# A change to a kernel

A Trainium2 kernel in Tile for eight cores. Each change is traced through the code before it is run; then its result is given, and at the end why.

## The inputs

From the reference program:

~~~python
kernel_name = 'mk_prb_d1_jaxref_r8_5c60a5'
~~~

The reference program's inputs, by name, type and shape, before any split over the cores:

~~~text
L0_attn_x: bfloat16 [16, 256, 128]
L0_attn_Wq: bfloat16 [128, 128]
L0_attn_bq: bfloat16 [128]
L0_attn_Wk: bfloat16 [128, 128]
L0_attn_bk: bfloat16 [128]
L0_attn_Wv: bfloat16 [128, 128]
L0_attn_bv: bfloat16 [128]
L0_attn_Wo: bfloat16 [128, 128]
L0_attn_bo: bfloat16 [128]
L0_attn_R: bfloat16 [8, 8]
L0_ffn_router_w: bfloat16 [8, 128]
L0_ffn_w1: bfloat16 [8, 512, 128]
L0_ffn_b1: bfloat16 [8, 512]
L0_ffn_w2: bfloat16 [8, 128, 512]
L0_ffn_b2: bfloat16 [8, 128]
~~~

## The kernel

This version passes the check below.

~~~python
import math
from concourse import mybir
BF = mybir.dt.bfloat16
F32 = mybir.dt.float32
U32 = mybir.dt.uint32
AF = mybir.ActivationFunctionType
ALU = mybir.AluOpType
AX = mybir.AxisListType
ET = mybir.EngineType
E, NT, C = 8, 4, 128
MESH = ("core_a", "core_b", "hbm")
AG = "R p f -> S p R f"
def input_shard_spec():
    return {
        "L0_attn_x": (MESH, None, None),
        "L0_ffn_w1": (MESH, None, None),
        "L0_ffn_b1": (MESH, None),
        "L0_ffn_w2": (MESH, None, None),
    }
def kernel(tc, ins, outs):
    nc = tc.nc
    with tc.sbuf_pool(name="const", bufs=1) as cp, tc.sbuf_pool(name="work", bufs=1) as wp, \
            tc.sbuf_pool(name="hp", bufs=18) as hp, \
            tc.psum_pool(name="at", bufs=2) as atp, tc.psum_pool(name="hq", bufs=3) as hqp, \
            tc.psum_pool(name="yp", bufs=3) as yp:
        with tc.manual_schedule(engines={ET.PE, ET.Activation, ET.DVE, ET.Pool, ET.SP}):
            body(tc, nc, ins, outs, cp, wp, hp, atp, hqp, yp)
def body(tc, nc, ins, outs, cp, wp, hp, atp, hqp, yp):
    x = ins["L0_attn_x"]
    W = [ins["L0_attn_W" + s] for s in "qkvo"]
    bq, bk, bv, bo = (ins["L0_attn_b" + s] for s in "qkvo")
    R = ins["L0_attn_R"]
    rw = ins["L0_ffn_router_w"]
    w1, b1, w2, b2 = (ins["L0_ffn_" + s] for s in ("w1", "b1", "w2", "b2"))
    out = outs[0]
    D = C - 1
    nc.scalar.preload_act_table_set("natural_log_exp_and_others")
    x_sb = cp.tile([128, NT, C], BF, name="x_sb")
    w1n = cp.tile([128, 4, C], BF, name="w1n")
    w2n = cp.tile([128, 512], BF, name="w2n")
    wn = cp.tile([128, 4, C], BF, name="wn")
    b1n = cp.tile([128, 4], BF, name="b1n")
    rw_sb = cp.tile([E, C], BF, name="rw_sb")
    w1f = cp.tile([128, 4, C], BF, name="w1f")
    wf = cp.tile([128, 3, C], BF, name="wf")
    bG = cp.tile([128, NT, C], BF, name="bG")
    rr = cp.tile([128, 8], BF, name="rr")
    nc.sync.dma_start(out=x_sb[:, 0:2, :], in_=x[0, :, :].rearrange("(p j) c -> p j c", j=2))
    nc.scalar.dma_start(out=w1n[:], in_=w1[0, :, :].rearrange("(p j) c -> p j c", j=4))
    nc.sync.dma_start(out=x_sb[:, 2:4, :], in_=x[1, :, :].rearrange("(j p) c -> p j c", j=2))
    nc.scalar.dma_start(out=wn[:, 0, :], in_=W[0][:, :])
    nc.sync.dma_start(out=wn[:, 1, :], in_=W[1][:, :])
    nc.sync.dma_start(out=rw_sb[:], in_=rw[:, :])
    nc.sync.dma_start(out=rr[:], in_=R[:, :].rearrange("(o d) m -> o d m", o=1).broadcast_to([16, 8, 8]))
    nc.sync.dma_start(out=w2n[:], in_=w2[0, :, :])
    nc.sync.dma_start(out=wn[:, 2, :], in_=W[2][:, :])
    ones = cp.tile([128, 128], BF, name="ones")
    nc.vector.memset(ones[:], 1.0)
    nc.gpsimd.dma_start(out=b1n[:], in_=b1[0, :].rearrange("(p j) -> p j", j=4))
    ident = cp.tile([128, 128], BF, name="ident")
    nc.gpsimd.affine_select(out=ident[:], in_=ones[:], compare_op=ALU.is_equal, fill=0.0, base=0, pattern=[[-1, 128]], channel_multiplier=1)
    bqkv = cp.tile([128, 3], BF, name="bqkv")
    for k, bb in enumerate((bq, bk, bv)):
        nc.gpsimd.dma_start(out=bqkv[:, k:k + 1], in_=bb[:].rearrange("(p o) -> p o", o=1))
    warm = cp.tile([128, 512], BF, name="warm")
    nc.vector.memset(warm[:], 1.0)
    eps = cp.tile([128, 1], F32, name="eps")
    nc.vector.memset(eps[:], 1e-5)
    eps8 = cp.tile([128, 1], F32, name="eps8")
    nc.vector.memset(eps8[:], 1e-8)
    xn = wp.tile([128, NT, C], BF, name="xn")
    nc.vector.memset(xn[:, :, D:C], 1.0)
    gateb = wp.tile([128, NT, 32], BF, name="gateb")
    nc.vector.memset(gateb[:], 0.0)
    nc.vector.memset(gateb[:, :, 8:9], 1.0)
    nc.vector.memset(bG[:], 0.0)
    nc.sync.dma_start(out=wn[:, 3, :], in_=W[3][:, :])
    for t in range(NT):
        nc.sync.dma_start(out=bG[t * 32:t * 32 + 8, t, :], in_=b2[:, :])
        nc.sync.dma_start(out=bG[t * 32 + 8:t * 32 + 9, t, :], in_=bo[:].rearrange("(o c) -> o c", o=1))
    w1o = wp.tile([128, 512], BF, name="w1o")
    w1a = [wp.tile([128, E, 256], BF, name="w1a%d" % k) for k in range(2)]
    w2a = wp.tile([128, E, 512], BF, name="w2a")
    every0 = [wp.tile([64, 8, 256], BF, name="every0%d" % k) for k in range(2)]
    every2 = wp.tile([64, 8, 256], BF, name="every2")
    every3 = [wp.tile([32, 8, 256], BF, name="every3%d" % k) for k in range(2)]
    with tc.collective(replica_groups=[list(range(8))], shared_outs=[w1a[0][:], w1a[1][:], w2a[:], every0[0][:], every0[1][:], every2[:], every3[0][:], every3[1][:]], sems=8) as cc:
        bd = cp.tile([128, 16, 8], BF, name="bd")
        def warmup(n, cols=512):
            ps = atp.tile([128, 512], F32, name="wps", tag="at")
            for _ in range(n):
                nc.tensor.matmul(ps[:, 0:cols], lhsT=ones[:], rhs=warm[:, 0:cols], start=True, stop=True)
        warmup(4)
        def tr(ps, srcs, at=0):
            for i, s in enumerate(srcs):
                nc.tensor.transpose(ps[:, at + i * 128:at + (i + 1) * 128], s, ident[:])
        def tps(pool, tag):
            return pool.tile([128, 1024], BF, name="tps", tag=tag)
        xT = wp.tile([128, 512], BF, name="xT")
        xnT = wp.tile([128, 512], BF, name="xnT")
        warmup(4, 128)
        st = wp.tile([128, NT, 6], F32, name="st")
        mv = wp.tile([128, NT, 2], F32, name="mv")
        rstd = wp.tile([128, NT, 1], F32, name="rstd")
        lnv = wp.tile([128, NT, 1], F32, name="lnv")
        for t in range(2):
            nc.vector.bn_stats(st[:, t, :], x_sb[:, t, :])
        for t in range(2):
            nc.vector.bn_aggr(mv[:, t, :], st[:, t, :])
        def gather(k, dst, src, pat=AG):
            inc = cc.remote_dma_broadcast_einops(dst, src, remote_sem=cc.sems[k], repeat=pat, **({} if pat is AG else {"sizes": {"j": 2}}))
            cc.wait_inc(cc.sems[k], inc, acquire=[dst])
        nc.vector.tensor_tensor(w1f[:, 0:2, 0:D], w1n[:, 0:2, D:C].broadcast_to([128, 2, D]), w1n[:, 0:2, 0:D], ALU.subtract)
        nc.vector.tensor_scalar(w1f[:, :, D:C], b1n[:].rearrange("p (j o) -> p j o", o=1), -1.0, None, ALU.mult)
        nc.scalar.activation(lnv[:, 0:2, :], mv[:, 0:2, 1:2], AF.Ln, bias=eps[:])
        nc.scalar.activation(w1f[:, 2, 0:D], w1n[:, 2, 0:D], AF.Identity, bias=w1n[:, 2, D:C], scale=-1.0)
        nc.scalar.activation(rstd[:, 0:2, :], lnv[:, 0:2, :], AF.Exp, scale=-0.5)
        nc.gpsimd.tensor_tensor(w1f[:, 3, 0:D], w1n[:, 3, D:C].broadcast_to([128, D]), w1n[:, 3, 0:D], ALU.subtract)
        ps1 = [tps(hqp, "h"), tps(hqp, "h")]
        for k in range(2):
            tr(ps1[k], [w1f[:, 2 * k + j, :] for j in range(2)])
        psx = tps(yp, "y")
        tr(psx, [x_sb[:, t, :] for t in range(NT)])
        nc.scalar.copy(w1o[:, 0:256], ps1[0][:, 0:256])
        gather(0, w1a[0][:], w1o[:, 0:256])
        nc.scalar.copy(w1o[:, 256:512], ps1[1][:, 0:256])
        gather(1, w1a[1][:], w1o[:, 256:512])
        nc.gpsimd.affine_select(out=bd[:], in_=ones[:].rearrange("p (h m) -> p h m", m=8), compare_op=ALU.is_ge, fill=0.0, base=0, pattern=[[-8, 16], [0, 8]], channel_multiplier=1)
        nc.gpsimd.affine_select(out=bd[:], in_=bd[:], compare_op=ALU.is_ge, fill=0.0, base=7, pattern=[[8, 16], [0, 8]], channel_multiplier=-1)
        bdf = bd[:].rearrange("p h m -> p (h m)")
        warmup(4, 128)
        for t in range(2, 4):
            nc.vector.bn_stats(st[:, t, :], x_sb[:, t, :])
        for t in range(2, 4):
            nc.vector.bn_aggr(mv[:, t, :], st[:, t, :])
        nc.scalar.activation(lnv[:, 2:4, :], mv[:, 2:4, 1:2], AF.Ln, bias=eps[:])
        nc.scalar.activation(rstd[:, 2:4, :], lnv[:, 2:4, :], AF.Exp, scale=-0.5)
        def fold(a, b):
            nc.vector.tensor_tensor(wf[:, a:b, 0:D], wn[:, a:b, 0:D], wn[:, a:b, D:C].broadcast_to([128, b - a, D]), ALU.subtract)
            nc.vector.tensor_copy(wf[:, a:b, D:C], bqkv[:, a:b].rearrange("p (k o) -> p k o", o=1))
        def normalize(t):
            nc.vector.tensor_scalar(xn[:, t, 0:D], x_sb[:, t, 0:D], mv[:, t, 0:1], rstd[:, t, :], ALU.subtract, ALU.mult)
        fold(0, 2)
        for t in range(NT):
            normalize(t)
        fold(2, 3)
        bdr = cp.tile([128, 16, 8], BF, name="bdr")
        nc.gpsimd.tensor_mul(bdr[:], bd[:], rr[:].rearrange("p (o m) -> p o m", o=1).broadcast_to([128, 16, 8]))
        bdrf = bdr[:].rearrange("p h m -> p (h m)")
        bdneg = cp.tile([128, 128], BF, name="bdneg")
        nc.gpsimd.tensor_scalar(bdneg[:], bdf, -0.5, None, ALU.mult)
        isq = 1.0 / math.sqrt(8.0)
        wT = cp.tile([128, 264], BF, name="wT")
        wqT, wkT, rwT = wT[:, 0:128], wT[:, 128:256], wT[:, 256:264]
        ps5 = tps(atp, "at")
        nc.tensor.transpose(ps5[:, 256:264], rw_sb[:], ident[0:8, 0:8])
        tr(ps5, [wf[:, 0, :], wf[:, 1, :]])
        nc.scalar.copy(wT[:], ps5[:, 0:264])
        ps4 = tps(atp, "at")
        tr(ps4, [xn[:, 0, :], xn[:, 1, :]])
        nc.scalar.copy(xnT[:, 0:256], ps4[:, 0:256])
        ps4 = tps(hqp, "h")
        tr(ps4, [xn[:, 2, :], xn[:, 3, :]])
        nc.vector.tensor_copy(xnT[:, 256:512], ps4[:, 0:256])
        nc.scalar.copy(xT[:], psx[:, 0:512])
        t2 = [wp.tile([128, 512], BF, name="t2%d" % b) for b in range(2)]
        def squares(b):
            ps = atp.tile([128, 512], F32, name="pskq", tag="at")
            for k, wt in enumerate((wkT, wqT)):
                nc.tensor.matmul(ps[:, k * 256:(k + 1) * 256], lhsT=wt, rhs=xnT[:, b * 256:(b + 1) * 256], start=True, stop=True)
            nc.scalar.activation(t2[b][:], ps[:], AF.Square, scale=isq)
        squares(0)
        w2v = w2n[:].rearrange("c (p j) -> c j p", j=4)
        ps2 = tps(hqp, "h")
        tr(ps2, [w2v[:, j, :] for j in range(4)])
        w2w = wp.tile([128, 768], BF, name="w2w")
        w2o, woT, wvT = w2w[:, 0:512], w2w[:, 512:640], w2w[:, 640:768]
        iota8 = cp.tile([128, NT, 2, E], U32, name="iota8")
        nc.gpsimd.iota(iota8[:].rearrange("p t k e -> p (t k) e"), pattern=[[0, 2 * NT], [1, E]], base=0, channel_multiplier=0)
        nc.vector.tensor_copy(w2o, ps2[:, 0:512])
        gather(2, w2a[:], w2o)
        lgs = wp.tile([128, NT + 1, E], F32, name="lgs")
        lg = yp.tile([128, 512], F32, name="lg", tag="y")
        for t in range(NT):
            nc.tensor.matmul(lg[:, t * 8:t * 8 + 8], lhsT=xT[:, t * 128:(t + 1) * 128], rhs=rwT, start=True, stop=True)
        nc.tensor.matmul(lg[:, 32:40], lhsT=ones[:], rhs=rwT, start=True, stop=True)
        nc.vector.tensor_copy(lgs[:].rearrange("p t e -> p (t e)"), lg[:, 0:40])
        bc = [128, NT, E]
        lo = wp.tile([128, NT, E], F32, name="lo")
        nc.gpsimd.tensor_tensor(lo[:], lgs[:, NT:NT + 1, :].broadcast_to(bc), mv[:, :, 0:1].broadcast_to(bc), ALU.mult)
        nc.gpsimd.tensor_tensor(lo[:], lgs[:, 0:NT, :], lo[:], ALU.subtract)
        nc.gpsimd.tensor_tensor(lo[:], lo[:], rstd[:].broadcast_to(bc), ALU.mult)
        squares(1)
        wR = cp.tile([128, 2, 128], BF, name="wR")
        wrp = yp.tile([128, 512], F32, name="wrp", tag="y")
        for k in range(2):
            nc.tensor.matmul(wrp[:, k * 128:(k + 1) * 128], lhsT=wf[:, k, :], rhs=bdrf, start=True, stop=True)
        nc.vector.tensor_scalar(wR[:].rearrange("p a b -> p (a b)"), wrp[:, 0:256], isq, None, ALU.mult)
        hs = {}
        DV = (12, 15) + tuple(range(17, 32, 2))
        xb = wp.tile([128, 2, C], F32, name="xb")
        gB = wp.tile([128, 2, E, 128], BF, name="gB")
        xg = wp.tile([128, 2, E, 128], BF, name="xg")
        ysum = {}
        gd = nc.dram_tensor("gate_rows", [2, E, 128], BF, kind="Internal")
        acc = wp.tile([128, NT, C], F32, name="acc")
        mine = wp.tile([128, NT, C], BF, name="mine")
        units = [(e, t) for e in range(E) for t in (0, 1)] + [(e, 2) for e in range(E)] + [(e, 3) for e in range(E)]
        halves = [(e, 0) for e in range(5)] + [(e, 1) for e in range(5)] + [(e, k) for e in range(5, E) for k in range(2)]
        state = {"h": 0, "y": 0}
        def h_next(eng=None):
            i = state["h"]
            state["h"] += 1
            early = i < 12 and i % 2
            ps = (yp if early else hqp).tile([128, 512], F32, name="hps", tag="y" if early else "h")
            h = hp.tile([128, 512], BF, name="h", tag="hs")
            if i < 16:
                e, k = halves[i]
                for j in range(2):
                    nc.tensor.matmul(ps[:, j * 256:(j + 1) * 256], lhsT=w1a[k][:, e, j * 128:(j + 1) * 128], rhs=xnT[:, 0:256], start=True, stop=True)
                for t in range(2):
                    hs[e, t, k] = [h[:, j * 256 + t * 128:j * 256 + t * 128 + 128] for j in range(2)]
            else:
                e, t = units[i]
                for j in range(4):
                    js = slice(j * 128, (j + 1) * 128)
                    nc.tensor.matmul(ps[:, js], lhsT=w1a[j // 2][:, e, j % 2 * 128:j % 2 * 128 + 128], rhs=xg[:, t - 2, e, :], start=True, stop=True)
                for k in range(2):
                    hs[e, t, k] = [h[:, (2 * k + j) * 128:(2 * k + j + 1) * 128] for j in range(2)]
            eng = eng or ("v" if i in DV else "s")
            if eng == "s":
                nc.scalar.activation(h[:], ps[:], AF.Relu, scale=-1.0)
            else:
                nc.vector.tensor_scalar(h[:], ps[:], -1.0, 0.0, ALU.mult, ALU.max)
        ak = atp.tile([128, 512], F32, name="ak", tag="at")
        def kproj(b):
            for j in range(2):
                t = 2 * b + j
                sl = slice(t * 128, (t + 1) * 128)
                nc.tensor.matmul(ak[:, sl], lhsT=xnT[:, sl], rhs=wR[:, 1, :], start=True, stop=False)
                nc.tensor.matmul(ak[:, sl], lhsT=t2[b][:, j * 128:(j + 1) * 128], rhs=bdneg[:], start=False, stop=True)
        h_next("v")
        h_next("s")
        kproj(0)
        top = wp.tile([128, NT, 8], F32, name="top")
        tix = wp.tile([128, NT, 8], U32, name="tix")
        for t in range(NT):
            nc.vector.max(top[:, t, :], lo[:, t, :])
        for t in range(NT):
            nc.vector.max_index(tix[:, t, :], top[:, t, :], lo[:, t, :])
        pe_ = wp.tile([128, NT, E], F32, name="pe_")
        nc.gpsimd.tensor_tensor(pe_[:], lo[:], top[:, :, 0:1].broadcast_to(bc), ALU.subtract)
        ps5 = tps(hqp, "h")
        tr(ps5, [wn[:, 3, :], wf[:, 2, :]])
        nc.vector.tensor_copy(w2w[:, 512:768], ps5[:, 0:256])
        msk2 = wp.tile([128, NT, 2, E], F32, name="msk2")
        nc.vector.tensor_tensor(msk2[:], iota8[:], tix[:, :, 0:2].rearrange("p t (k o) -> p t k o", o=1).broadcast_to([128, NT, 2, E]), ALU.is_equal)
        msk = wp.tile([128, NT, E], F32, name="msk")
        nc.gpsimd.tensor_tensor(msk[:], msk2[:, :, 0, :], msk2[:, :, 1, :], ALU.add)
        h_next("v")
        kproj(1)
        kp = wp.tile([128, 512], BF, name="kp")
        nc.scalar.activation(kp[:], ak[:], AF.Exp)
        nc.scalar.activation(pe_[:], pe_[:], AF.Exp)
        aq = atp.tile([128, 512], F32, name="aq", tag="at")
        for b in range(2):
            sl = slice(b * 256, (b + 1) * 256)
            nc.tensor.matmul(aq[:, sl], lhsT=wR[:, 0, :], rhs=xnT[:, sl], start=True, stop=False)
            nc.tensor.matmul(aq[:, sl], lhsT=bdneg[:], rhs=t2[b][:, 256:512], start=False, stop=True)
        qp = wp.tile([128, 512], BF, name="qp")
        gate = wp.tile([128, NT, E], F32, name="gate")
        ssum = wp.tile([128, NT], F32, name="ssum")
        den = wp.tile([128, NT, 1], F32, name="den")
        denf = den[:].rearrange("p t o -> p (t o)")
        pm = wp.tile([128, NT, E], F32, name="pm")
        nc.gpsimd.tensor_tensor(pm[:], pe_[:], msk[:], ALU.mult)
        nc.vector.reduce_sum(ssum[:], pe_[:], AX.X)
        h_next("s")
        h_next("s")
        nc.vector.reduce_sum(denf, pm[:], AX.X)
        h_next("s")
        nc.vector.scalar_tensor_tensor(denf, ssum[:], 1e-9, denf, ALU.mult, ALU.add)
        h_next("v")
        nc.vector.reciprocal(den[:], den[:])
        nc.vector.tensor_tensor(gate[:], pm[:], den[:].broadcast_to(bc), ALU.mult)
        nc.gpsimd.tensor_copy(gateb[:, :, 0:8], gate[:])
        vv = wp.tile([128, NT, C], BF, name="vv")
        vps = yp.tile([128, 512], F32, name="vps", tag="y")
        for t in range(NT):
            sl = slice(t * 128, (t + 1) * 128)
            nc.tensor.matmul(vps[:, sl], lhsT=xnT[:, sl], rhs=wvT, start=True, stop=True)
        nc.vector.tensor_copy(vv[:].rearrange("p t c -> p (t c)"), vps[:])
        h_next("s")
        h_next("v")
        h_next("s")
        def y_next():
            i = state["y"]
            state["y"] += 1
            e, t = units[i]
            if t < 2:
                y = yp.tile([128, C], F32, name="y", tag="y")
            else:
                y = ysum[t]
            for j in range(4):
                js = slice(j * 128, (j + 1) * 128)
                nc.tensor.matmul(y[:], lhsT=hs[e, t, j // 2][j % 2], rhs=w2a[:, e, js], start=(t < 2 and j == 0), stop=(j == 3 and (t < 2 or e == E - 1)))
            g = gate[:, t, e:e + 1]
            if t >= 2:
                if e == E - 1:
                    nc.vector.tensor_tensor(mine[:, t, :], y[:], x_sb[:, t, :], ALU.add)
            elif e == 0:
                nc.vector.tensor_scalar(acc[:, t, :], y[:], g, None, ALU.mult)
            else:
                dst = mine if e == E - 1 else acc
                nc.vector.scalar_tensor_tensor(dst[:, t, :], y[:], g, acc[:, t, :], ALU.mult, ALU.add)
            tail = out[:, :, :].rearrange("(r b) (h p j) c -> b h p r (j c)", b=2, h=2, j=2)
            if i in (12, 13):
                nc.gpsimd.tensor_tensor(acc[:, t, :], acc[:, t, :], xb[:, t, :], ALU.add)
            if i == 15:
                for k in range(2):
                    ps = slice(k * 64, (k + 1) * 64)
                    gather(3 + k, every0[k][:], mine[ps, 0:2, :].rearrange("p t c -> p (t c)"))
                    nc.sync.dma_start(out=out[:, :, :].rearrange("(r b) (p j) c -> b p r (j c)", b=2, j=2)[0, ps], in_=every0[k][:])
            elif i == 23:
                gather(5, every2[:], mine[:, 2, :], "R (p j) f -> S p R (j f)")
                nc.sync.dma_start(out=tail[1, 0], in_=every2[:])
            elif i == 31:
                for k in range(2):
                    gather(6 + k, every3[k][:], mine[k * 64:(k + 1) * 64, 3, :], "R (p j) f -> S p R (j f)")
                for k, eng in enumerate((nc.sync, nc.scalar)):
                    eng.dma_start(out=tail[1, 1, k * 32:(k + 1) * 32], in_=every3[k][:])
        def attention_out():
            G = wp.tile([128, 128], BF, name="G")
            ps6 = tps(atp, "at")
            tr(ps6, [gateb[:].rearrange("p t e -> p (t e)")])
            nc.scalar.copy(G[:], ps6[:, 0:128])
            for k in range(2):
                nc.sync.dma_start(out=gd[k, :, :], in_=G[64 + k * 32:72 + k * 32, :])
            for k in range(2):
                nc.sync.dma_start(out=gB[:, k, :, :], in_=gd[k:k + 1, :, :].broadcast_to([128, E, 128]))
            for k in range(2):
                nc.gpsimd.tensor_tensor(xg[:, k, :, :], gB[:, k, :, :], xnT[:, 256 + k * 128:384 + k * 128].rearrange("p (o t) -> p o t", o=1).broadcast_to([128, E, 128]), ALU.mult)
            yield
            nc.scalar.activation(qp[:], aq[:], AF.Exp)
            kvps = atp.tile([128, 512], F32, name="kvps", tag="at")
            for b in range(2):
                for j in range(2):
                    t = b * 2 + j
                    nc.tensor.matmul(kvps[:, b * 128:(b + 1) * 128], lhsT=vv[:, t, :], rhs=kp[:, t * 128:(t + 1) * 128], start=(j == 0), stop=(j == 1))
            kvb = wp.tile([128, 2, 128], BF, name="kvb")
            nc.vector.tensor_mul(kvb[:], kvps[:, 0:256].rearrange("p (b f) -> p b f", b=2), bdf.rearrange("p (o f) -> p o f", o=1).broadcast_to([128, 2, 128]))
            yield
            zps = atp.tile([128, 512], F32, name="zps", tag="at")
            nc.tensor.matmul(zps[:], lhsT=bdf, rhs=qp[:], start=True, stop=True)
            z = wp.tile([128, 512], F32, name="z")
            zr = wp.tile([128, 512], BF, name="zr")
            nc.scalar.activation(z[:], zps[:], AF.Ln, bias=eps8[:])
            yield
            mps = atp.tile([128, 512], F32, name="mps", tag="at")
            for b in range(2):
                nc.tensor.matmul(mps[:, b * 128:(b + 1) * 128], lhsT=kvb[:, b, :], rhs=woT, start=True, stop=True)
            kvo = wp.tile([128, 256], BF, name="kvo")
            nc.scalar.activation(zr[:], z[:], AF.Exp, scale=-1.0)
            nc.vector.tensor_copy(kvo[:], mps[:, 0:256])
            yield
            qn = wp.tile([128, 512], BF, name="qn")
            nc.vector.tensor_mul(qn[:], qp[:], zr[:])
            yield
            def base(dst, t, stop):
                nc.tensor.matmul(dst, lhsT=G[:], rhs=bG[:, t, :], start=True, stop=False)
                nc.tensor.matmul(dst, lhsT=qn[:, t * 128:(t + 1) * 128], rhs=kvo[:, t // 2 * 128:t // 2 * 128 + 128], start=False, stop=stop)
            bps = atp.tile([128, 256], F32, name="base", tag="at")
            for t in range(2):
                base(bps[:, t * 128:(t + 1) * 128], t, True)
            nc.vector.tensor_tensor(xb[:], bps[:].rearrange("p (t c) -> p t c", t=2), x_sb[:, 0:2, :], ALU.add)
            yield
            for t in (2, 3):
                ysum[t] = atp.tile([128, C], F32, name="ysum", tag="at")
                base(ysum[t][:], t, False)
            yield
        ao, due = attention_out(), [1, 2, 4, 6, 8, 9, 12]
        while state["y"] < 32:
            lag = state["h"] - state["y"]
            if state["h"] < 32:
                h_next()
            y_next()
            if due and state["y"] >= due[0]:
                due.pop(0)
                next(ao)
            if lag > 4 and state["y"] < 32 and state["y"] % 2 == 0:
                y_next()
~~~

## The check

Each version is built for the chip and then run in the instruction-level simulator with its race detector on. The run must end, and the outputs must be finite and agree with the reference within bounds. A version can fail by a data race, a semaphore race, a deadlock, NaN or inf, wrong values, a read of memory that it has not written, or a refusal by the build. The simulator fills memory that was never written with NaN and refuses most reads of bytes that still belong to an earlier tile. Tile gives a tile its slot at its first write; tiles of one tag take their slots in the order in which the code first writes them, while other ready work may be reordered; a deadlock over slots is found when the kernel is built.

## Change 1, to the kernel above

~~~diff
--- before.py
+++ after.py
@@ -283,7 +283,7 @@
         h_next("v")
         nc.vector.reciprocal(den[:], den[:])
         nc.vector.tensor_tensor(gate[:], pm[:], den[:].broadcast_to(bc), ALU.mult)
-        nc.gpsimd.tensor_copy(gateb[:, :, 0:8], gate[:])
+        nc.vector.tensor_copy(gateb[:, :, 0:8], gate[:])
         vv = wp.tile([128, NT, C], BF, name="vv")
         vps = yp.tile([128, 512], F32, name="vps", tag="y")
         for t in range(NT):
@@ -338,8 +338,6 @@
                 nc.sync.dma_start(out=gd[k, :, :], in_=G[64 + k * 32:72 + k * 32, :])
             for k in range(2):
                 nc.sync.dma_start(out=gB[:, k, :, :], in_=gd[k:k + 1, :, :].broadcast_to([128, E, 128]))
-            for k in range(2):
-                nc.gpsimd.tensor_tensor(xg[:, k, :, :], gB[:, k, :, :], xnT[:, 256 + k * 128:384 + k * 128].rearrange("p (o t) -> p o t", o=1).broadcast_to([128, E, 128]), ALU.mult)
             yield
             nc.scalar.activation(qp[:], aq[:], AF.Exp)
             kvps = atp.tile([128, 512], F32, name="kvps", tag="at")
@@ -374,14 +372,17 @@
                 base(bps[:, t * 128:(t + 1) * 128], t, True)
             nc.vector.tensor_tensor(xb[:], bps[:].rearrange("p (t c) -> p t c", t=2), x_sb[:, 0:2, :], ALU.add)
             yield
+            for k, eng in enumerate((nc.vector, nc.gpsimd)):
+                eng.tensor_tensor(xg[:, k, :, :], gB[:, k, :, :], xnT[:, 256 + k * 128:384 + k * 128].rearrange("p (o t) -> p o t", o=1).broadcast_to([128, E, 128]), ALU.mult)
+            yield
             for t in (2, 3):
                 ysum[t] = atp.tile([128, C], F32, name="ysum", tag="at")
                 base(ysum[t][:], t, False)
             yield
-        ao, due = attention_out(), [1, 2, 4, 6, 8, 9, 12]
+        ao, due = attention_out(), [1, 2, 4, 6, 7, 8, 10, 12]
         while state["y"] < 32:
             lag = state["h"] - state["y"]
-            if state["h"] < 32:
+            if state["h"] < 32 and not (state["h"] == 16 and state["y"] < 11):
                 h_next()
             y_next()
             if due and state["y"] >= due[0]:
~~~

### Trace

1. Hunks in order.
 - `gateb[:, :, 0:8]` is copied from `gate` by `nc.vector` instead of `nc.gpsimd`.
 - The two `nc.gpsimd.tensor_tensor(xg[:, k, ...])` multiplies leave the first segment of `attention_out`, which keeps G, `gd` and `gB`.
 - A new segment after the `xb` add writes `xg[:, 0]` on Vector and `xg[:, 1]` on GpSimd, followed by its own `yield`. The generator now has 8 yields.
 - `due` becomes `[1, 2, 4, 6, 7, 8, 10, 12]`, and `h_next()` gains the guard `not (state["h"] == 16 and state["y"] < 11)`.

2. The `gateb` copy: fp32 [128, 4, 8] in SBUF to bf16 in SBUF, legal on Vector. Its producer `gate` and the earlier memsets of `gateb` are Vector instructions too. The Trainium skill (VectorE: DVE Perf Modes) says a same-engine read-after-write is not made safe by the pipeline drain; here Tile tracks the tiles' dependencies and emits the semaphores. The reader is the transpose in segment 1, traced after the copy, so it gets its edge.

3. Operands of the new multiplies: `gB[:, k]` is [128, 8, 128] bf16, the broadcast of xnT is [128, 8, 128], and all of it is SBUF starting at partition 0. Both engines can take this and no PSUM operand reaches GpSimd. `gB` is written by the DMA in segment 1, `xnT[:, 256:512]` long before. No tile is added, so space is unchanged.

4. Who reads `xg`? Only `h_next` with i >= 16: `rhs=xg[:, t - 2, e, :]`. For i = 16, `units[16]` is (0, 2), hence `xg[:, 0, 0, :]`. Question: is the Vector write traced before that call? The starting count is needed. Calls before the loop: "v", "s", then "v", then "s", "s", "s", "v", then "s", "v", "s". That is 10, so h = 10 and y = 0.

5. The loop by hand. `lag` is taken before `h_next`, and one due entry at most is popped per trip.
 - Trip 1: lag 10, h 11, y 1, segment 1. y is odd, so no extra y.
 - Trip 2: lag 10, h 12, y 2, segment 2; extra y gives 3.
 - Trip 3: lag 9, h 13, y 4, segment 3; extra gives 5.
 - Trip 4: lag 8, h 14, y 6, segment 4; extra gives 7.
 - Trip 5: lag 7, h 15, y 8 >= 7, segment 5 (`qn`); extra gives 9.
 - Trip 6: lag 6, h 16, y 10 >= 8, segment 6 (`xb`); lag 6 > 4 and y 10 is even, so the extra gives 11.
 - Trip 7 begins with h = 16, y = 11, and `due` = [10, 12].

6. Does the guard hold at trip 7? `state["y"] < 11` is 11 < 11, false, so `not (...)` is true and `h_next()` runs with i = 16. Segment 7 is popped only after this trip's `y_next()`, when y = 12. Thus the matmuls reading `xg[:, 0, 0, :]` are traced before any write of `xg`. The extra y in trip 6 does not consult `due`, which is what lets y jump past the guard. The guard never blocks a call.

7. Could another line supply these bytes? `xg` is declared with `wp.tile` and has no memset; the removed gpsimd pair was its sole earlier writer. Dependency tracking can only order a read after writes already traced, so the later Vector write becomes a write-after-read. The read does not wait for it.

8. The rest. Trip 7 then does y 12, segment 7, extra y 13 (i = 12 uses `xb`, written in segment 6). Trip 8 traces i = 17, after the `xg` writes, then y 14 and segment 8. `ysum` first appears in y i = 16, so it exists by then. Eight due entries match eight yields, with no StopIteration. The "at" tag keeps its order: kvps, zps, mps, base, then two ysum tiles, so that order of first writes is not altered.

9. Weighing: the read of `xg[:, 0, 0, :]` ahead of its first write is fixed by trace order and occurs on every schedule. A tile has no slot before its first write, and memory never written holds NaN. The forecast is an unwritten read at h unit 16; NaN spreading through expert 0 of token tile 2 would be the later symptom.

Verdict before the run: it reads memory that it has not written, or goes out of bounds (chance of passing: 4 in 100).

### Result

The version read memory that it had not written, or went out of bounds.

~~~text
concourse.bass_interp.WorkerFailure: Worker process crashed during simulation: 1 (exit code 1), 2 (exit code 1), 4 (exit code 1), 5 (exit code 1), 6 (exit code 1), 7 (exit code 1), 8 (exit code 1)
Worker 1 raised RuntimeError: Attempt to read data for sbuf tensor xg_300 (id: 52) accessed memory that's uninitialized
(The other workers' errors are in this exception's `raised`, and on stderr.)
~~~

## Trying a fix

Step 6 already finds this fault. Worker 1 names `xg_300` (id 52), the tile of `rhs=xg[:, t - 2, e, :]` at i = 16. With y = 11 the bound 11 lets that call through; a bound of 12 holds it until segment 7 is traced.

~~~diff
--- before.py
+++ after.py
@@ -383,5 +383,5 @@
         while state["y"] < 32:
             lag = state["h"] - state["y"]
-            if state["h"] < 32 and not (state["h"] == 16 and state["y"] < 11):
+            if state["h"] < 32 and not (state["h"] == 16 and state["y"] < 12):
                 h_next()
             y_next()
~~~

Trip 7 now skips `h_next`, reaches y = 12, traces both `xg` writes, and its extra y gives 13. Trip 8 traces i = 16, then y = 14 and segment 8. Sixteen h units cover y units up to 15, and h then stays ahead through 31. All 8 segments are popped, and the order of first writes within each tag is unchanged. The remaining risk is a fault hidden so far behind the stopped simulation; it looks small. Chance of passing: 93 in 100.

The patched version passed the check.

The pass confirms that holding unit 16 until y is 12 puts both `xg` writes first; it was not run on a chip. The patch cures the fault and keeps every line of the change but the bound. It gives up tracing unit 16 ahead of y units 11 and 12. The bound stays tied to the seventh `due` entry, 10, and to the extra `y_next()`, so a change to either needs a recount.

## Why change 1 failed

A read traced before its write gets no dependency on it; that rule follows from how Tile records accesses, and the run bears it out. Before the change the multiplies stood in the first segment, popped on trip 1, six trips ahead of unit 16.

A chip would be harmed too: unit 16 would multiply whatever those SBUF bytes held, since nothing makes the matmul wait for the multiply (not run).

The trace in hindsight. The forecast was right. Steps 5 and 6 decided it, and both hold on a recount: the six trips end at y 1, 3, 5, 7, 9 and 11 with h from 11 to 16, and the eight `due` entries match the eight yields.

The result settles the question of step 7: no other line supplies the bytes. The `gateb` copy on Vector and the Vector/GpSimd split of the multiplies stand in the patched version as well. No step rested on left-out lines.

To carry over. When a write moves to a later segment of a generator and a counter guard is meant to hold back its reader, run the loop trip by trip, including extra increments that skip the pop, and check that the write is traced before the first read.
